# A change to a kernel

A Trainium2 kernel in raw Bass. Each change is traced through the code before it is run; then its result is given, and at the end why.

## The inputs

From the reference program:

~~~python
kernel_name = 'mk_adj_resnorm_d2_adj_r2_8b9ff2'
~~~

The reference program's inputs, by name, type and shape:

~~~text
x: float32 [128, 64, 384]
adj: bool [128, 64, 64]
L0_gnn_Wq: float32 [384, 384]
L0_gnn_bq: float32 [384]
L0_gnn_Wk: float32 [384, 384]
L0_gnn_bk: float32 [384]
L0_gnn_Wv: float32 [384, 384]
L0_gnn_bv: float32 [384]
L0_gnn_Wf: float32 [384, 384]
L0_gnn_bf: float32 [384]
L1_gnn_W: float32 [12, 384, 32]
L1_gnn_b: float32 [32]
L1_gnn_w_src: float32 [12, 32, 1]
L1_gnn_w_dst: float32 [12, 32, 1]
L1_gnn_H_w: float32 [384, 384]
L1_gnn_H_b: float32 [384]
~~~

## The kernel

This version passes the check below. Parts that the changes do not touch are left out, as marked.

~~~python
import numpy as np
import concourse.bass as bass
from concourse import mybir
from contextlib import ExitStack
def graph_attention_pair(nc, x_tok, x_feat, adj_nodes, wq, bq, wk, bk, wv, bv, wf, bf,
                         w1, b1, w_src, w_dst, hw_t, hb, out):
    F32, F32R, U8 = mybir.dt.float32, mybir.dt.float32r, mybir.dt.uint8
    ALU, ACT, AX = mybir.AluOpType, mybir.ActivationFunctionType, mybir.AxisListType
    P = 128
    TOKENS, D = x_tok.shape
    N = adj_nodes.shape[0]
    KT = D // P
    H0, DH0 = 6, 64
    H1, DH1 = 12, 32
    J0, J1 = H0 // 2, H1 // 2
    G = 2
    B = G * P // N
    C = G * P
    CHUNKS = TOKENS // C
    SCALE = float(DH0) ** -0.5
    NEG = 9000000000000000.0
    MASKED = -999.0
    ALPHA = 0.2
    EPS = 1e-5
    HEADS_PER_TILE = P // DH1
    LAST = 4
    CONSTS = 11
    BIAS_LOADS = 16 * (1 + 4 + P // DH1 + 1)
    BIAS0_READY = 7
    ROWS = 2 * HEADS_PER_TILE
    scratch = nc.dram_tensor("terms_scratch", (2, KT, ROWS, C), F32).ap()
    ctx = ExitStack()
    with ctx:
        def sb(name, shape, dt=F32):
            return ctx.enter_context(nc.sbuf_tensor(name, shape, dt))
        def pb(name):
            return ctx.enter_context(nc.psum_tensor(name, [P, 512], F32))
        def sem(name):
            return ctx.enter_context(nc.semaphore(name))
        W = {n: (sb(n + "_hi", [P, KT, D], F32R), sb(n + "_lo", [P, KT, D], F32R))
             for n in ("wq", "wk", "wv", "wf", "w1", "hw")}
        ident = sb("ident", [P, P])
        ones = sb("ones", [P, P])
        bq_col, bk_col, bv_col, hb_col = (sb(n, [P, KT]) for n in ("bq_col", "bk_col", "bv_col", "hb_col"))
        hb_half = sb("hb_half", [P, KT])
        b1_col, b1_neg, b1_neg1 = (sb(n, [P, 1]) for n in ("b1_col", "b1_neg", "b1_neg1"))
        bv_rep = sb("bv_rep", [P, KT, P])
        bias0 = sb("bias0", [P, D])
        bf_rep = sb("bf_rep", [P, D])
        w_terms = sb("w_terms", [P, KT, 32])
# ... lines 51 to 72 left out
        mv = [sb(f"mv{i}", [P, G, 2]) for i in range(2)]
        ve = [sb(f"ve{i}", [P, G]) for i in range(2)]
        rstd = [sb(f"rstd{i}", [P, G]) for i in range(2)]
        x1 = sb("x1", [P, G, D])
# ... lines 77 to 83 left out
        nbr = [sb(f"nbr{i}", [P, J1, C]) for i in range(2)]
        own_row = [sb(f"own_row{i}", [J1 * B, P]) for i in range(2)]
        own = sb("own", [P, J1 * B])
        a1 = sb("a1", [P, J1, C])
# ... lines 88 to 90 left out
        u = sb("u", [P, KT, C])
        z = sb("z", [P, KT, C])
        res = [sb(f"res{i}", [P, G, D]) for i in range(2)]
        warm = sb("warm", [P, 1])
        bank = [pb(f"bank{i}") for i in range(8)]
        s_const = sem("s_const")
        s_wload = [sem("s_wload0"), sem("s_wload1")]
        s_bias_load = sem("s_bias_load")
        s_terms_load = sem("s_terms_load")
        s_split = sem("s_split")
        s_prep = sem("s_prep")
        s_prep_mm = sem("s_prep_mm")
        s_x_in = [sem("s_x_in0"), sem("s_x_in1")]
        s_tok_in = [sem("s_tok_in0"), sem("s_tok_in1")]
        s_adj_in = [sem("s_adj_in0"), sem("s_adj_in1")]
        s_adj1_in = [sem("s_adj1_in0"), sem("s_adj1_in1")]
# ... lines 107 to 113 left out
        s_y, s_bn, s_mv, s_ve, s_rstd, s_x1 = (sem(n) for n in ("s_y", "s_bn", "s_mv", "s_ve", "s_rstd", "s_x1"))
        s_x1t, s_x1t_sb, s_x1h, s_x1l = (sem(n) for n in ("s_x1t", "s_x1t_sb", "s_x1h", "s_x1l"))
# ... lines 116 to 120 left out
            sem(n) for n in ("s_add1", "s_lrelu", "s_msk1", "s_max1", "s_sub1", "s_exp1", "s_sum1", "s_rec1", "s_p1a"))
        s_p1b, s_add1b, s_mean2, s_shift2, s_warm = (sem(n) for n in ("s_p1b", "s_add1b", "s_mean2", "s_shift2", "s_warm"))
        s_t1, s_t1_sb, s_t1b_sb, s_pv1, s_neg, s_el, s_u1, s_u2, s_gated, s_z, s_zt = (
            sem(n) for n in ("s_t1", "s_t1_sb", "s_t1b_sb", "s_pv1", "s_neg", "s_el", "s_u1", "s_u2", "s_gated", "s_z", "s_zt"))
        s_bn2, s_mv2, s_ve2, s_rstd2, s_res = (sem(n) for n in ("s_bn2", "s_mv2", "s_ve2", "s_rstd2", "s_res"))
        s_out = [sem("s_out0"), sem("s_out1")]
        stage_w = [t[:, :, :].rearrange("p j t -> p (j t)")[:, 0:KT * D].rearrange("p (k n) -> p k n", n=D) for t in nbr]
        wf_full = a1[:, :, :].rearrange("p j t -> p (j t)")[:, 0:KT * D].rearrange("p (k n) -> p k n", n=D)
        def head3(b):
            return b[:, 0:KT * P].rearrange("p (f t) -> p f t", t=P)
        def blocks(t):
            return t[:, :, :].rearrange("p j (b n) -> p (j b) n", n=N)
        def s0_all(i):
            return s0[i][:, :, :].rearrange("p g (c n) -> p (g c) n", n=N)
        def stat0_out(i, what):
            return st0[i][:, what, :, :].rearrange("p g c -> p (g c)")
        def stat0(i, what):
            return stat0_out(i, what).unsqueeze(2).broadcast_to([P, G * 2 * J0, N])
        HALF1 = J1 * B // 2
        def a1_part(part):
            return blocks(a1)[:, part * HALF1:(part + 1) * HALF1, :]
        def stat1_out(what, part):
            return st1[:, what, part * HALF1:(part + 1) * HALF1]
        def stat1(what, part):
            return stat1_out(what, part).unsqueeze(2).broadcast_to([P, HALF1, N])
        def own_part(part):
            return own[:, part * HALF1:(part + 1) * HALF1].unsqueeze(2).broadcast_to([P, HALF1, N])
        def nbr_part(i, part):
            return blocks(nbr[i])[:, part * HALF1:(part + 1) * HALF1, :]
        def p1_blocks(g, halves):
            for heads, bk in ((slice(0, 8), bank[4 + 2 * g]), (slice(8, H1), bank[5 + 2 * g])):
                n = heads.stop - heads.start
                for b in halves:
                    r = slice(b * N, (b + 1) * N)
                    yield p1T[r, g, heads, r], bk[r, 0:n * N].rearrange("p (h q) -> p h q", q=N)
        def upto(T, k, per, n):
            return T * per + (n - k * per)
        def wait(eng, s, T, on, k, per, n):
            if on(k):
                eng.wait_ge(s, upto(T, k, per, n))
        def last(T, on, *uses):
            return [(s, upto(T, k, per, n)) for s, k, per, n in uses if on(k)][:1]
        def wait_last(eng, T, on, *uses):
            for s, v in last(T, on, *uses):
                eng.wait_ge(s, v)
        def wait_apart(eng, *waits):
            values = [(s, v if isinstance(v, int) else eng.compute_val(v)) for s, v in waits]
            eng.wait_ge(s_const, CONSTS)
            for s, v in values:
                eng.wait_ge(s, v)
        def dma_count(sems, T, par, on, k, times=1):
            c = (par + k) % 2
            return [(sems[c], T * (8 * times) + (16 * times - 8 * times * (k + c)))] if on(k) else []
        def wait_dma(eng, sems, T, par, on, k, times=1):
            for s, v in dma_count(sems, T, par, on, k, times):
                eng.wait_ge(s, v)
        def steps(eng, step):
            first = LAST + 2
            end = CHUNKS - 1
            rounds = (end - first) // 2
            def exists(t):
                return lambda k: 0 <= t - k < CHUNKS
            for t in range(first):
                step(t, t % 2, exists(t))
            with eng.Fori(0, rounds) as i:
                for half in range(2):
                    step(i * 2 + (first + half), half, lambda k: True)
            for t in range(first + 2 * rounds, CHUNKS + LAST + 1):
                step(t, t % 2, exists(t))
        block = ctx.enter_context(nc.Block())
        @block.sync
        def _(sp):
            weights = (wq, wk, wv, wf, w1, hw_t)
            for n, w in enumerate(weights):
                if n >= 2:
                    sp.wait_ge(s_split, 2 * (n - 1))
                sp.dma_start(stage_w[n % 2], w.rearrange("(k p) n -> p k n", p=P)).then_inc(s_wload[n % 2], 16)
            sp.dma_start(wf_full, wf.rearrange("(k p) n -> p k n", p=P)).then_inc(s_bias_load, 16)
            for col, b in ((bq_col, bq), (bk_col, bk), (bv_col, bv), (hb_col, hb)):
                sp.dma_start(col[:, :], b.rearrange("(k p) -> p k", p=P), allow_slow_non_contiguous=True).then_inc(s_bias_load, 16)
            for q in range(HEADS_PER_TILE):
                sp.dma_start(b1_col[q * DH1:(q + 1) * DH1, :], b1.rearrange("(e o) -> e o", o=1), allow_slow_non_contiguous=True).then_inc(s_bias_load, 16)
            sp.dma_start(bf_rep[:, :], bf.rearrange("(o n) -> o n", o=1).broadcast_to([P, D])).then_inc(s_bias_load, 16)
            sp.wait_ge(s_const, CONSTS)
            for kind, w in enumerate((w_src, w_dst)):
                wr = w.rearrange("(f a) e -> a e f", a=HEADS_PER_TILE)
                for q in range(HEADS_PER_TILE):
                    c = kind * HEADS_PER_TILE + (q % 2) * 2 + q // 2
                    sp.dma_start(w_terms[q * DH1:(q + 1) * DH1, :, c], wr[q], allow_slow_non_contiguous=True).then_inc(s_terms_load, 16)
            def offset(T, k):
                return (T - k) * C
            def load(T, par, on, k):
                i = (par + k) % 2
                tok = offset(T, k)
                wait(sp, s_xl, T, on, k + 2, 1, 1)
                sp.dma_start(xt[i][:, :, :], x_feat.rearrange("(k p) t -> p k t", p=P)[:, :, bass.ds(tok, C)]).then_inc(s_x_in[i], 16)
                wait(sp, s_mask, T, on, k + 2, 1, 1)
                for half in range(2):
                    sp.dma_start(adj[i][half * N:(half + 1) * N, :], adj_nodes[:, bass.ds(tok, C)]).then_inc(s_adj_in[i], 16)
            def load_tokens(T, par, on, k):
                i, tok = (par + k) % 2, offset(T, k)
                wait(sp, s_xb, T, on, k + 2, 1, 1)
                sp.dma_start(xtok[i][:, :, :], x_tok[bass.ds(tok, C), :].rearrange("(g p) n -> p g n", p=P)
                             ).then_inc(s_tok_in[i], 16)
            def load_adj1(T, par, on, k):
                i, tok = (par + k) % 2, offset(T, k)
                wait(sp, s_no_edge, T, on, k + 2, 1, 1)
                for half in range(2):
                    sp.dma_start(adj1[i][half * N:(half + 1) * N, :],
                                 adj_nodes[:, bass.ds(tok, C)]).then_inc(s_adj1_in[i], 16)
            def exchange(T, par, on, k):
                i = (par + k) % 2
                wait(sp, s_add1, T, on, k + 2, 1, 1)
                wait(sp, s_add1b, T, on, k + 2, 1, 1)
                wait(sp, s_own_t, T, on, k + 2, 1, 1)
                wait(sp, s_terms_sb, T, on, k, 1, 1)
                for f in range(KT):
                    sp.dma_start(scratch[i, f], terms[32 * f:32 * f + ROWS, :]).then_inc(s_scratch, 16)
                wait(sp, s_scratch, T, on, k, 16 * KT, 16 * KT)
                for half in range(2):
                    sp.dma_start(own_row[i][:, half * N:(half + 1) * N],
                                 scratch[i, :, 2 * half:2 * half + 2].rearrange("f u (b n) -> f (u b) n", n=N)).then_inc(s_own_row, 16)
                for half in range(2):
                    r = HEADS_PER_TILE + 2 * half
                    sp.dma_start(nbr[i][half * N:(half + 1) * N, :, :].rearrange("p (f u) t -> p f (u t)", f=KT),
                                 scratch[i, :, r:r + 2].rearrange("f u t -> f (u t)").unsqueeze(0).broadcast_to([N, KT, 2 * C])
                                 ).then_inc(s_nbr, 16)
            def step(T, par, on):
                if not isinstance(T, int):
                    for k in (-2, -1, 2, 4):
                        sp.compute_val(offset(T, k))
                        for t in range(KT):
                            sp.compute_val(offset(T, k) * 4)
                    for per, n, k in ((1, 1, 0), (1, 1, 1), (2, 2, 4), (1, 1, 4), (1, 1, 2), (16 * KT, 16 * KT, 2)):
                        sp.compute_val(upto(T, k, per, n))
                if on(-2):
                    load(T, par, on, -2)
                if on(-1):
                    load_tokens(T, par, on, -1)
                if on(2):
                    load_adj1(T, par, on, 2)
                if on(4):
                    i, tok = par, offset(T, 4)
                    wait(sp, s_res, T, on, 4, 2, 2)
                    sp.dma_start(out[bass.ds(tok, C), :].rearrange("(g p) n -> p g n", p=P),
                                 res[i][:, :, :]).then_inc(s_out[i], 16)
                if on(2):
                    exchange(T, par, on, 2)
            for c in range(2):
                load(c - 2, c, lambda k: k == -2, -2)
            load_tokens(-1, 1, lambda k: k == -1, -1)
            steps(sp, step)
            for i in range(2):
                sp.wait_ge(s_out[i], 16 * CHUNKS // 2)
        @block.gpsimd
        def _(pool):
            pool.memset(ident[:, :], 0.0).then_inc(s_const, 1)
            pool.memset(ones[:, :], 1.0).then_inc(s_const, 1)
            pool.memset(masked_val[:, :], MASKED).then_inc(s_const, 1)
            pool.memset(w_terms[:, :, :], 0.0).then_inc(s_const, 1)
            pool.memset(power[:, :], -0.5).then_inc(s_const, 1)
            pool.memset(p0T[:, :, :, :], 0.0).then_inc(s_const, 1)
            pool.memset(p1T[:, :, :, :], 0.0).then_inc(s_const, 1)
            pool.memset(eps_first[:, :], EPS).then_inc(s_const, 1)
            pool.memset(eps_last[:, :], 4 * EPS).then_inc(s_const, 1)
            pool.memset(zero[:, :], 0.0).then_inc(s_const, 1)
            pool.wait_ge(s_const, CONSTS - 1)
            pool.affine_select(out=ident[:, :], in_=ident[:, :], compare_op=ALU.not_equal, fill=1.0, base=0,
                               pattern=[[-1, P]], channel_multiplier=1).then_inc(s_const, 1)
            pool.wait_ge(s_prep, BIAS0_READY)
            def input_low(T, par, on, k):
                i = (par + k) % 2
                wait(pool, s_xh, T, on, k, 1, 1)
                wait(pool, s_v, T, on, k + 2, 2, 2)
                pool.tensor_tensor(xl[i][:, :, :], xt[i][:, :, :], xh[i][:, :, :].bitcast(F32),
                                   ALU.subtract).then_inc(s_xl, 1)
            def inverse_std(T, on, k, s_moments, s_eps, s_done, n, eps):
                wait(pool, s_moments, T, on, k, 2, 2)
                pool.tensor_tensor(ve[n][:, :], mv[n][:, :, 1], eps, ALU.add).then_inc(s_eps, 1)
                wait(pool, s_eps, T, on, k, 1, 1)
                pool.tensor_tensor(rstd[n][:, :], ve[n][:, :], power[:, :], ALU.pow).then_inc(s_done, 1)
            def step(T, par, on):
                if on(3):
                    wait(pool, s_own, T, on, 3, 1, 1)
                    wait(pool, s_nbr, T, on, 3, 32, 32)
                    wait(pool, s_t1, T, on, 4, 2, 2)
                    pool.tensor_tensor(a1_part(1), nbr_part(1 - par, 1), own_part(1), ALU.add).then_inc(s_add1b, 1)
                if on(2):
                    wait(pool, s_x1t_sb, T, on, 2, 2, 2)
                    wait(pool, s_gate, T, on, 3, 3, 3)
                    pool.tensor_tensor(x1l[:, :, :], x1T[par][:, :, :], x1h[:, :, :].bitcast(F32), ALU.subtract).then_inc(s_x1l, 1)
                if on(3):
                    for part in range(2):
                        wait(pool, s_max1, T, on, 3, 2, part + 1)
                        pool.tensor_tensor(a1_part(part), a1_part(part), stat1(0, part), ALU.subtract).then_inc(s_sub1, 1)
                if on(-1):
                    input_low(T, par, on, -1)
                if on(0):
                    wait(pool, s_max0, T, on, 0, 1, 1)
                    pool.tensor_tensor(s0_all(par), s0_all(par), stat0(par, 0), ALU.subtract).then_inc(s_sub0, 1)
                if on(3):
                    wait(pool, s_rec1, T, on, 3, 2, 2)
                    pool.tensor_tensor(a1_part(1), a1_part(1), stat1(2, 1), ALU.mult).then_inc(s_p1b, 1)
                if on(4):
                    inverse_std(T, on, 4, s_mv2, s_ve2, s_rstd2, 1, eps_last[:, :])
                    wait(pool, s_rstd2, T, on, 4, 1, 1)
                    wait(pool, s_res, T, on, 5, 2, 2)
                    pool.tensor_tensor(ve[1][:, :], mv[1][:, :, 0], rstd[1][:, :], ALU.mult).then_inc(s_mean2, 1)
                    wait(pool, s_mean2, T, on, 4, 1, 1)
                    pool.tensor_tensor(shift[:, :], zero[:, :], ve[1][:, :], ALU.subtract).then_inc(s_shift2, 1)
                if on(0):
                    wait(pool, s_rec0, T, on, 0, 1, 1)
                    pool.tensor_tensor(s0_all(par), s0_all(par), stat0(par, 2), ALU.mult).then_inc(s_p0, 1)
                if on(1):
                    inverse_std(T, on, 1, s_mv, s_ve, s_rstd, 0, eps_first[:, :])
                if on(0):
                    wait_dma(pool, s_tok_in, T, par, on, 0)
                    wait(pool, s_y, T, on, 2, 2, 2)
                    pool.tensor_tensor(xb[par][:, :, :], xtok[par][:, :, :],
                                       bias0[:, :].unsqueeze(1).broadcast_to([P, G, D]), ALU.add).then_inc(s_xb, 1)
            input_low(-1, 1, lambda k: k == -1, -1)
            steps(pool, step)
        @block.scalar
        def _(act):
            act.wait_ge(s_const, CONSTS)
            act.activation(warm[:, :], ones[:, 0:1], ACT.Exp).then_inc(s_warm, 1)
            act.wait_ge(s_prep, BIAS0_READY)
            act.wait_ge(s_bias_load, BIAS_LOADS)
            def input_high(T, par, on, k):
                i = (par + k) % 2
                wait_dma(act, s_x_in, T, par, on, k)
                wait(act, s_v, T, on, k + 2, 2, 2)
                act.activation(xh[i][:, :, :], xt[i][:, :, :], ACT.Copy).then_inc(s_xh, 1)
            def exp1(T, on, part):
                wait(act, s_sub1, T, on, 3, 2, part + 1)
                act.activation(a1_part(part), a1_part(part), ACT.Exp).then_inc(s_exp1, 1)
            input_high(-1, 1, lambda k: k == -1, -1)
            def step(T, par, on):
                if on(4):
                    for g in range(G):
                        wait(act, s_pv1, T, on, 4, 2, g + 1)
                        wait(act, s_u1, T, on, 5, 2, 2)
                        act.activation(el[:, :, g * P:(g + 1) * P], head3(bank[2 + g]), ACT.Relu,
                                       bias=b1_neg[:, :], scale=-1.0).then_inc(s_neg, 1)
                    wait(act, s_neg, T, on, 4, 2, 2)
                    act.activation(el[:, :, :], el[:, :, :], ACT.Exp, scale=-1.0).then_inc(s_el, 1)
                if on(0):
                    for m in range(KT):
                        wait(act, s_qk, T, on, 0, 3, m + 1)
                        wait(act, s_s0, T, on, 1, 2, 2)
                        b = bank[m % 2]
                        act.activation(qT[:, m, :], b[:, 0:C], ACT.Identity, bias=bq_col[:, m:m + 1]).then_inc(s_qk_sb, 1)
                        act.activation(kT[:, m, :], b[:, C:2 * C], ACT.Identity, bias=bk_col[:, m:m + 1]).then_inc(s_qk_sb, 1)
                if on(2):
                    for g in range(G):
                        wait(act, s_x1t, T, on, 2, 2, g + 1)
                        wait(act, s_gate, T, on, 3, 3, 3)
                        act.activation(x1h[:, :, g * P:(g + 1) * P], head3(bank[2 + g]), ACT.Copy).then_inc(s_x1h, 1)
                    for g in range(G):
                        wait(act, s_z, T, on, 4, 1, 1)
                        act.activation(x1T[par][:, :, g * P:(g + 1) * P], head3(bank[2 + g]), ACT.Copy).then_inc(s_x1t_sb, 1)
                if on(1):
                    for g in range(G):
                        wait(act, s_t0, T, on, 1, 2, g + 1)
                        wait(act, s_pv0, T, on, 2, 2, g + 1)
                        for b in range(2):
                            r = slice(b * N, (b + 1) * N)
                            act.activation(p0T[r, g, :, r], bank[2 + g][r, 0:J0 * P].rearrange("p (h q) -> p h q", q=N),
                                           ACT.Copy).then_inc(s_t0_sb, 1)
                if on(0):
                    for g in range(G):
# ... lines 392 to 424 left out
                for m in range(KT):
                    if on(2):
                        wait(act, s_gate, T, on, 2, 3, m + 1)
                        wait(act, s_gated, T, on, 4, 1, 1)
                        act.activation(gate[par][:, m, :], bank[1 - m % 2][:, 0:C], ACT.Tanh,
                                       bias=hb_half[:, m:m + 1], scale=0.5).then_inc(s_gate_sb, 1)
                    if on(2) and m == 0:
                        wait(act, s_terms, T, on, 2, 1, 1)
                        wait(act, s_scratch, T, on, 3, 16 * KT, 16 * KT)
                        act.activation(terms[0:96, :], bank[3][0:96, 0:C], ACT.Copy).then_inc(s_terms_sb, 1)
                    if on(3) and m < G:
                        wait(act, s_t1, T, on, 3, 2, m + 1)
                        wait(act, s_pv1, T, on, 4, 2, m + 1)
                        for out_ap, in_ap in p1_blocks(m, (0, 1) if m == 0 else (0,)):
                            act.activation(out_ap, in_ap, ACT.Copy).then_inc((s_t1_sb, s_t1b_sb)[m], 1)
            steps(act, step)
        @block.vector
        def _(dve):
            for n, name in enumerate(W):
                hi, lo = W[name]
                dve.wait_ge(s_wload[n % 2], 16 * (n // 2 + 1))
                dve.tensor_copy(hi[:, :, :], stage_w[n % 2]).then_inc(s_split, 1)
                dve.wait_ge(s_split, 2 * n + 1)
                dve.tensor_tensor(lo[:, :, :], stage_w[n % 2], hi[:, :, :].bitcast(F32), ALU.subtract).then_inc(s_split, 1)
            dve.wait_ge(s_bias_load, BIAS_LOADS)
            dve.wait_ge(s_const, CONSTS)
            for k in range(KT):
                dve.tensor_scalar(bv_rep[:, k, :], ones[:, :], bv_col[:, k:k + 1], None, ALU.mult).then_inc(s_prep, 1)
            dve.tensor_scalar(hb_half[:, :], hb_col[:, :], 0.5, None, ALU.mult).then_inc(s_prep, 1)
            dve.tensor_scalar(b1_neg[:, :], b1_col[:, :], -1.0, None, ALU.mult).then_inc(s_prep, 1)
            dve.tensor_scalar(b1_neg1[:, :], b1_col[:, :], -1.0, -1.0, ALU.mult, ALU.add).then_inc(s_prep, 1)
            dve.wait_ge(s_prep_mm, 1)
            dve.tensor_tensor(bias0[:, :], bank[0][:, 0:D], bf_rep[:, :], ALU.add).then_inc(s_prep, 1)
            dve.wait_ge(s_prep, BIAS0_READY)
            def mask0(T, par, on, k):
                i = (par + k) % 2
                wait_dma(dve, s_adj_in, T, par, on, k, 2)
                wait(dve, s_s0_sb, T, on, k + 2, 2, 2)
                dve.tensor_scalar(bias_m[i][:, :], adj[i][:, :], 1.0, NEG, ALU.subtract, ALU.mult).then_inc(s_mask, 1)
            def residual(T, par, on, g):
                wait(dve, s_wf, T, on, 1, 2, g + 1)
                wait(dve, s_xb, T, on, 1, 1, 1)
                wait(dve, s_x1, T, on, 2, 2, 2)
                dve.tensor_tensor(y[:, g, :], bank[1 - g][:, 0:D], xb[1 - par][:, g, :], ALU.add).then_inc(s_y, 1)
            def step(T, par, on):
                if on(4):
                    for g in range(G):
# ... lines 472 to 474 left out
                        dve.scalar_tensor_tensor(u[:, :, g * P:(g + 1) * P], el[:, :, g * P:(g + 1) * P], b1_neg1[:, :],
                                                 head3(bank[2 + g]), ALU.add, ALU.max).then_inc(s_u1, 1)
                    wait(dve, s_u1, T, on, 4, 2, 2)
                    dve.scalar_tensor_tensor(u[:, :, :], u[:, :, :], b1_col[:, :], x1T[par][:, :, :],
                                             ALU.add, ALU.subtract).then_inc(s_u2, 1)
                if on(3):
                    wait_dma(dve, s_adj1_in, T, par, on, 3, 2)
                    wait(dve, s_msk1, T, on, 4, 2, 2)
                    dve.tensor_scalar(no_edge[:, :], adj1[1 - par][:, :], 0.0, None, ALU.is_equal).then_inc(s_no_edge, 1)
                    wait(dve, s_own_t, T, on, 3, 1, 1)
                    wait(dve, s_add1b, T, on, 4, 1, 1)
# ... lines 486 to 531 left out
                if on(3):
                    wait(dve, s_exp1, T, on, 3, 2, 2)
                    dve.tensor_reduce(stat1_out(1, 1), a1_part(1), AX.X, ALU.add).then_inc(s_sum1, 1)
                    for part in range(2):
                        wait(dve, s_sum1, T, on, 3, 2, part + 1)
# ... lines 537 to 546 left out
                if on(3):
                    wait(dve, s_rec1, T, on, 3, 2, 1)
                    dve.tensor_tensor(a1_part(0), a1_part(0), stat1(2, 0), ALU.mult).then_inc(s_p1a, 1)
                if on(1):
                    residual(T, par, on, 1)
                if on(0):
                    wait(dve, s_exp0, T, on, 0, 1, 1)
                    dve.tensor_reduce(stat0_out(par, 1), s0_all(par), AX.X, ALU.add).then_inc(s_sum0, 1)
                    wait(dve, s_sum0, T, on, 0, 1, 1)
                    dve.reciprocal(stat0_out(par, 2), stat0_out(par, 1)).then_inc(s_rec0, 1)
# ... lines 557 to 559 left out
                        dve.bn_stats(ln[0][:, g, :], y[:, g, :]).then_inc(s_bn, 1)
                    for g in range(G):
                        wait_apart(dve, *last(T, on, (s_bn, 1, 2, g + 1)))
                        dve.bn_aggr(mv[0][:, g, :], ln[0][:, g, :]).then_inc(s_mv, 1)
                if on(-1):
                    mask0(T, par, on, -1)
                if on(1):
                    wait(dve, s_rstd, T, on, 1, 1, 1)
                    wait(dve, s_x1t, T, on, 2, 2, 2)
                    for g in range(G):
                        dve.tensor_scalar(x1[:, g, :], y[:, g, :], mv[0][:, g, 0:1], rstd[0][:, g:g + 1],
                                          ALU.subtract, ALU.mult).then_inc(s_x1, 1)
                if on(3):
                    wait(dve, s_t1, T, on, 3, 2, 2)
                    wait(dve, s_pv1, T, on, 4, 2, 2)
                    for out_ap, in_ap in p1_blocks(1, (1,)):
                        dve.tensor_copy(out_ap, in_ap).then_inc(s_t1b_sb, 1)
            mask0(-1, 1, lambda k: k == -1, -1)
            steps(dve, step)
        @block.tensor
        def _(pe):
            pe.wait_ge(s_bias_load, BIAS_LOADS)
            pe.wait_ge(s_prep, KT)
            for k in range(KT):
                mm = pe.matmul(bank[0][:, 0:D], bv_rep[:, k, :], wf_full[:, k, :], start=(k == 0), stop=(k == KT - 1))
            mm.then_inc(s_prep_mm, 1)
            pe.wait_ge(s_split, 2 * len(W))
            pe.wait_ge(s_terms_load, 16 * 2 * HEADS_PER_TILE)
            pe.wait_ge(s_prep, BIAS0_READY)
            pe.wait_ge(s_const, CONSTS)
            def product(out_ap, left, right):
                for k in range(KT):
                    (lh, ll), (rh, rl) = left(k), right(k)
                    pe.matmul(out_ap, lh, rh, start=(k == 0), stop=False)
                    pe.matmul(out_ap, lh, rl, start=False, stop=False)
                    mm = pe.matmul(out_ap, ll, rh, start=False, stop=(k == KT - 1))
                return mm
            def weight(name, cols):
                return lambda k: tuple(w[:, k, cols] for w in W[name])
            def tokens(hi, lo, cols):
                return lambda k: (hi[:, k, cols], lo[:, k, cols])
            def step(T, par, on):
                prev = 1 - par
                for m in range(KT):
                    if on(0):
                        wait(pe, s_xl, T, on, 0, 1, 1)
                        if m == 0:
                            wait_last(pe, T, on, (s_gate_sb, 3, 3, 2), (s_y, 2, 2, 2), (s_v_sb, 1, 2, 2))
                        elif m == 1:
                            wait_last(pe, T, on, (s_gate_sb, 3, 3, 3), (s_y, 2, 2, 1), (s_v_sb, 1, 2, 1))
                        else:
                            wait(pe, s_qk_sb, T, on, 0, 6, 2)
                        fm = slice(m * P, (m + 1) * P)
                        b = bank[m % 2]
                        product(b[:, 0:C], weight("wq", fm), tokens(xh[par], xl[par], slice(0, C)))
                        product(b[:, C:2 * C], weight("wk", fm), tokens(xh[par], xl[par], slice(0, C))).then_inc(s_qk, 1)
                    if on(3) and m == 1:
                        wait(pe, s_own_row, T, on, 3, 32, 32)
                        wait(pe, s_t1b_sb, T, on, 4, 4, 4)
                        pe.matmul(bank[6][:, 0:J1 * B], own_row[prev][:, :], ident[0:J1 * B, 0:J1 * B],
                                  start=True, stop=True).then_inc(s_own_t, 1)
                if on(2):
                    for g in range(G):
                        wait(pe, s_x1, T, on, 2, 2, g + 1)
                        wait_last(pe, T, on, (s_u1, 4, 2, 2), (s_terms_sb, 3, 1, 1), (s_t0_sb, 2, 4, 2 * g + 2))
                        for f in range(KT):
                            mm = pe.transpose(bank[2 + g][:, f * P:(f + 1) * P], x1[:, g, f * P:(f + 1) * P], ident[:, :])
                        mm.then_inc(s_x1t, 1)
                for g in range(G):
                    if on(0):
                        if g == 0:
                            wait_last(pe, T, on, (s_t1_sb, 4, 4, 4), (s_s0_sb, 1, 2, 2))
                        wait(pe, s_qk_sb, T, on, 0, 6, 4 + 2 * g)
                        product(bank[1 - g][:, 0:D], tokens(xh[par], xl[par], slice(g * P, (g + 1) * P)),
                                weight("wv", slice(0, D))).then_inc(s_v, 1)
                    if on(1) and g == 0:
                        wait(pe, s_p0, T, on, 1, 1, 1)
                        for g0 in range(G):
                            wait(pe, s_x1t_sb, T, on, 2, 2, g0 + 1)
                            for j in range(J0):
                                mm = pe.transpose(bank[2 + g0][:, j * P:(j + 1) * P], s0[prev][:, g0, j * P:(j + 1) * P], ident[:, :])
                            mm.then_inc(s_t0, 1)
                if on(0):
                    for g in range(G):
                        for j in range(J0):
                            for b in range(2):
                                t = slice(g * P + b * N, g * P + (b + 1) * N)
                                for half in range(2):
                                    r = slice(half * DH0, (half + 1) * DH0)
                                    mm = pe.matmul(bank[4 + g][r, (2 * j + b) * N:(2 * j + b + 1) * N],
                                                   qT[r, j, t], kT[r, j, t], start=True, stop=True)
                        mm.then_inc(s_s0, 1)
                if on(1):
                    wait(pe, s_v_sb, T, on, 1, 2, 2)
                    for g in range(G):
# ... lines 655 to 657 left out
                        else:
                            wait_last(pe, T, on, (s_t1b_sb, 4, 4, 4), (s_cl, 2, 2, 2))
                        for head in range(H0):
                            for part in range(2):
                                r, c = (head % 2) * DH0 + part * 32, head * DH0 + part * 32
                                mm = pe.matmul(bank[6 + g][r:r + 32, head // 2 * P:(head // 2 + 1) * P],
                                               v[prev][:, g, c:c + 32], p0T[:, g, head, :], start=True, stop=True)
                        mm.then_inc(s_pv0, 1)
                if on(2):
                    wait(pe, s_x1l, T, on, 2, 1, 1)
                    for g in range(G):
                        wait_last(pe, T, on, (s_v_sb, 0, 2, g + 1), (s_gate_sb, 3, 3, 3 - g))
                        product(bank[1 - g][:, 0:D], tokens(x1h, x1l, slice(g * P, (g + 1) * P)),
                                weight("w1", slice(0, D))).then_inc(s_h, 1)
                if on(4):
                    wait(pe, s_z, T, on, 4, 1, 1)
                    for g in range(G):
                        wait_last(pe, T, on, (s_cl, 1, 2, g + 1), (s_own, 3, 1, 1), (s_t1b_sb, 4, 4, 4))
                        for f in range(KT):
                            mm = pe.transpose(bank[6 + g][:, f * P:(f + 1) * P], z[:, f, g * P:(g + 1) * P], ident[:, :])
                        mm.then_inc(s_zt, 1)
                if on(1):
                    for g in range(G):
                        wait(pe, s_cl, T, on, 1, 2, g + 1)
                        wait_last(pe, T, on, (s_h_sb, 2, 2, g + 1), (s_v_sb, 0, 2, g + 1))
                        product(bank[1 - g][:, 0:D], lambda j: (ch[:, g, j, :], cl[:, g, j, :]),
                                weight("wf", slice(0, D))).then_inc(s_wf, 1)
                if on(2):
                    for g in range(G):
                        wait(pe, s_h_sb, T, on, 2, 2, g + 1)
                        wait_last(pe, T, on, (s_t0_sb, 1, 4, 2 * g + 2), (s_x1t_sb, 2, 2, g + 1))
                        for f in range(KT):
                            mm = pe.transpose(bank[2 + g][:, f * P:(f + 1) * P], h[par][:, g, f * P:(f + 1) * P], ident[:, :])
                        mm.then_inc(s_ht, 1)
                for m in range(KT):
                    if on(2):
# ... lines 694 to 699 left out
                    if on(2) and m == 0:
                        wait(pe, s_th, T, on, 2, 2, 2)
                        for f in range(KT):
                            mm = pe.matmul(bank[3][32 * f:32 * f + 32, 0:C], w_terms[:, f, :], thT[:, f, :], start=True, stop=True)
                        mm.then_inc(s_terms, 1)
                    if on(3) and m < G:
                        g = m
# ... lines 707 to 712 left out
                        for j in range(J1):
                            mm = pe.transpose(bank[4 + 2 * g + j // 4][:, j % 4 * P:(j % 4 + 1) * P],
                                              a1[:, j, g * P:(g + 1) * P], ident[:, :])
                        mm.then_inc(s_t1, 1)
                if on(3):
                    for g in range(G):
                        wait(pe, (s_t1_sb, s_t1b_sb)[g], T, on, 3, 4, 4)
                        wait_last(pe, T, on, (s_th, 2, 2, 1) if g == 0 else (s_terms_sb, 2, 1, 1), (s_u1, 4, 2, 2))
                        for head in range(H1):
                            r = head % HEADS_PER_TILE * DH1
                            mm = pe.matmul(bank[2 + g][r:r + DH1, head // HEADS_PER_TILE * P:(head // HEADS_PER_TILE + 1) * P],
                                           h[prev][:, g, head * DH1:(head + 1) * DH1], p1T[:, g, head, :], start=True, stop=True)
                        mm.then_inc(s_pv1, 1)
            steps(pe, step)
INS = ("x_tok", "x_feat", "adj_nodes", "wq", "bq", "wk", "bk", "wv", "bv", "wf", "bf",
       "w1", "b1", "w_src", "w_dst", "hw_t", "hb")
def kernel(x, adj, L0_gnn_Wq, L0_gnn_bq, L0_gnn_Wk, L0_gnn_bk, L0_gnn_Wv, L0_gnn_bv, L0_gnn_Wf, L0_gnn_bf,
           L1_gnn_W, L1_gnn_b, L1_gnn_w_src, L1_gnn_w_dst, L1_gnn_H_w, L1_gnn_H_b):
    import concourse.bacc as bacc
    from concourse.bass_utils import run_bass_kernel_spmd
# ... lines 733 to 743 left out
    args = [nc.dram_tensor(n, a.shape, mybir.dt.from_np(a.dtype), kind="ExternalInput").ap() for n, a in arrays.items()]
    out = nc.dram_tensor("out", x_tok.shape, mybir.dt.float32, kind="ExternalOutput").ap()
# ... lines 746 to 749 left out
~~~

## The check

Each version is built for the chip and then run in the instruction-level simulator with its race detector on. The run must end, and the outputs must be finite and agree with the reference within bounds. A version can fail by a data race, a semaphore race, a deadlock, NaN or inf, wrong values, a read of memory that it has not written, or a refusal by the build. The simulator fills memory that was never written with NaN and refuses most reads of bytes that still belong to an earlier tile. The race detector takes semaphore waits and drains, with what follows from them, as order. Queue order serves between TensorE's matmuls and transposes, except in the row-tile case below; on another engine it does not order a compute instruction's write after an earlier compute instruction's read, whatever the distance. It also counts as data races, when nothing orders them, two engines on one PSUM bank and 32-partition quadrant, reads included; two matmuls from different row tiles of one tiling mode into one bank and quadrant; and two Pool instructions in which different Q7 cores both read or both write the same 16 partitions, the cores being counted from each operand's start partition. A wait on an engine's compute instruction covers its earlier compute instructions. Most reads of SBUF or PSUM bytes last written under another tensor's name are refused, padding included.

## Change 1, to the kernel above

~~~diff
--- before.py
+++ after.py
@@ -94,10 +94,10 @@
         warm = sb("warm", [P, 1])
         bank = [pb(f"bank{i}") for i in range(8)]
         s_const = sem("s_const")
-        s_wload = [sem("s_wload0"), sem("s_wload1")]
+        s_wload = [sem(f"s_wload_{n}") for n in W]
         s_bias_load = sem("s_bias_load")
         s_terms_load = sem("s_terms_load")
-        s_split = sem("s_split")
+        s_high, s_split = sem("s_high"), sem("s_split")
         s_prep = sem("s_prep")
         s_prep_mm = sem("s_prep_mm")
         s_x_in = [sem("s_x_in0"), sem("s_x_in1")]
@@ -124,8 +124,10 @@
             sem(n) for n in ("s_t1", "s_t1_sb", "s_t1b_sb", "s_pv1", "s_neg", "s_el", "s_u1", "s_u2", "s_gated", "s_z", "s_zt"))
         s_bn2, s_mv2, s_ve2, s_rstd2, s_res = (sem(n) for n in ("s_bn2", "s_mv2", "s_ve2", "s_rstd2", "s_res"))
         s_out = [sem("s_out0"), sem("s_out1")]
-        stage_w = [t[:, :, :].rearrange("p j t -> p (j t)")[:, 0:KT * D].rearrange("p (k n) -> p k n", n=D) for t in nbr]
-        wf_full = a1[:, :, :].rearrange("p j t -> p (j t)")[:, 0:KT * D].rearrange("p (k n) -> p k n", n=D)
+        stage_0, stage_1, wf_full = (t[:, :, :].rearrange("p j t -> p (j t)")[:, 0:KT * D].rearrange("p (k n) -> p k n", n=D)
+                                     for t in (*nbr, a1))
+        stages = {"wq": stage_0, "wk": stage_1, "wv": stage_0, "wf": wf_full, "w1": stage_1, "hw": stage_0}
+        ORDER = list(stages)
         def head3(b):
             return b[:, 0:KT * P].rearrange("p (f t) -> p f t", t=P)
         def blocks(t):
@@ -190,23 +192,23 @@
         block = ctx.enter_context(nc.Block())
         @block.sync
         def _(sp):
-            weights = (wq, wk, wv, wf, w1, hw_t)
-            for n, w in enumerate(weights):
-                if n >= 2:
-                    sp.wait_ge(s_split, 2 * (n - 1))
-                sp.dma_start(stage_w[n % 2], w.rearrange("(k p) n -> p k n", p=P)).then_inc(s_wload[n % 2], 16)
-            sp.dma_start(wf_full, wf.rearrange("(k p) n -> p k n", p=P)).then_inc(s_bias_load, 16)
-            for col, b in ((bq_col, bq), (bk_col, bk), (bv_col, bv), (hb_col, hb)):
-                sp.dma_start(col[:, :], b.rearrange("(k p) -> p k", p=P), allow_slow_non_contiguous=True).then_inc(s_bias_load, 16)
-            for q in range(HEADS_PER_TILE):
-                sp.dma_start(b1_col[q * DH1:(q + 1) * DH1, :], b1.rearrange("(e o) -> e o", o=1), allow_slow_non_contiguous=True).then_inc(s_bias_load, 16)
-            sp.dma_start(bf_rep[:, :], bf.rearrange("(o n) -> o n", o=1).broadcast_to([P, D])).then_inc(s_bias_load, 16)
-            sp.wait_ge(s_const, CONSTS)
-            for kind, w in enumerate((w_src, w_dst)):
-                wr = w.rearrange("(f a) e -> a e f", a=HEADS_PER_TILE)
+            def load_weight(n, source, after=None):
+                if after is not None:
+                    sp.wait_ge(s_split, after)
+                sp.dma_start(stages[ORDER[n]], source.rearrange("(k p) n -> p k n", p=P)).then_inc(s_wload[n], 16)
+            def load_biases():
+                for col, b in ((bq_col, bq), (bk_col, bk), (bv_col, bv), (hb_col, hb)):
+                    sp.dma_start(col[:, :], b.rearrange("(k p) -> p k", p=P), allow_slow_non_contiguous=True).then_inc(s_bias_load, 16)
                 for q in range(HEADS_PER_TILE):
-                    c = kind * HEADS_PER_TILE + (q % 2) * 2 + q // 2
-                    sp.dma_start(w_terms[q * DH1:(q + 1) * DH1, :, c], wr[q], allow_slow_non_contiguous=True).then_inc(s_terms_load, 16)
+                    sp.dma_start(b1_col[q * DH1:(q + 1) * DH1, :], b1.rearrange("(e o) -> e o", o=1), allow_slow_non_contiguous=True).then_inc(s_bias_load, 16)
+                sp.dma_start(bf_rep[:, :], bf.rearrange("(o n) -> o n", o=1).broadcast_to([P, D])).then_inc(s_bias_load, 16)
+            def load_terms():
+                sp.wait_ge(s_const, CONSTS)
+                for kind, w in enumerate((w_src, w_dst)):
+                    wr = w.rearrange("(f a) e -> a e f", a=HEADS_PER_TILE)
+                    for q in range(HEADS_PER_TILE):
+                        c = kind * HEADS_PER_TILE + (q % 2) * 2 + q // 2
+                        sp.dma_start(w_terms[q * DH1:(q + 1) * DH1, :, c], wr[q], allow_slow_non_contiguous=True).then_inc(s_terms_load, 16)
             def offset(T, k):
                 return (T - k) * C
             def load(T, par, on, k):
@@ -266,9 +268,17 @@
                                  res[i][:, :, :]).then_inc(s_out[i], 16)
                 if on(2):
                     exchange(T, par, on, 2)
-            for c in range(2):
-                load(c - 2, c, lambda k: k == -2, -2)
+            load_weight(0, wq)
+            load(-2, 0, lambda k: k == -2, -2)
+            load_weight(1, wk)
+            load_biases()
+            load_weight(3, wf)
+            load_weight(2, wv, after=1)
+            load(-1, 1, lambda k: k == -2, -2)
             load_tokens(-1, 1, lambda k: k == -1, -1)
+            load_weight(4, w1, after=2)
+            load_weight(5, hw_t, after=3)
+            load_terms()
             steps(sp, step)
             for i in range(2):
                 sp.wait_ge(s_out[i], 16 * CHUNKS // 2)
@@ -287,7 +297,6 @@
             pool.wait_ge(s_const, CONSTS - 1)
             pool.affine_select(out=ident[:, :], in_=ident[:, :], compare_op=ALU.not_equal, fill=1.0, base=0,
                                pattern=[[-1, P]], channel_multiplier=1).then_inc(s_const, 1)
-            pool.wait_ge(s_prep, BIAS0_READY)
             def input_low(T, par, on, k):
                 i = (par + k) % 2
                 wait(pool, s_xh, T, on, k, 1, 1)
@@ -335,6 +344,8 @@
                     inverse_std(T, on, 1, s_mv, s_ve, s_rstd, 0, eps_first[:, :])
                 if on(0):
                     wait_dma(pool, s_tok_in, T, par, on, 0)
+                    if not on(1):
+                        pool.wait_ge(s_prep, BIAS0_READY)
                     wait(pool, s_y, T, on, 2, 2, 2)
                     pool.tensor_tensor(xb[par][:, :, :], xtok[par][:, :, :],
                                        bias0[:, :].unsqueeze(1).broadcast_to([P, G, D]), ALU.add).then_inc(s_xb, 1)
@@ -343,9 +354,12 @@
         @block.scalar
         def _(act):
             act.wait_ge(s_const, CONSTS)
+            def high_half(n):
+                act.wait_ge(s_wload[n], 16)
+                act.activation(W[ORDER[n]][0][:, :, :], stages[ORDER[n]], ACT.Copy).then_inc(s_high, 1)
             act.activation(warm[:, :], ones[:, 0:1], ACT.Exp).then_inc(s_warm, 1)
-            act.wait_ge(s_prep, BIAS0_READY)
-            act.wait_ge(s_bias_load, BIAS_LOADS)
+            for n in range(2):
+                high_half(n)
             def input_high(T, par, on, k):
                 i = (par + k) % 2
                 wait_dma(act, s_x_in, T, par, on, k)
@@ -355,6 +369,10 @@
                 wait(act, s_sub1, T, on, 3, 2, part + 1)
                 act.activation(a1_part(part), a1_part(part), ACT.Exp).then_inc(s_exp1, 1)
             input_high(-1, 1, lambda k: k == -1, -1)
+            for n in range(2, len(ORDER)):
+                high_half(n)
+            act.wait_ge(s_bias_load, BIAS_LOADS)
+            act.wait_ge(s_prep, BIAS0_READY - 1)
             def step(T, par, on):
                 if on(4):
                     for g in range(G):
@@ -440,22 +458,10 @@
             steps(act, step)
         @block.vector
         def _(dve):
-            for n, name in enumerate(W):
-                hi, lo = W[name]
-                dve.wait_ge(s_wload[n % 2], 16 * (n // 2 + 1))
-                dve.tensor_copy(hi[:, :, :], stage_w[n % 2]).then_inc(s_split, 1)
-                dve.wait_ge(s_split, 2 * n + 1)
-                dve.tensor_tensor(lo[:, :, :], stage_w[n % 2], hi[:, :, :].bitcast(F32), ALU.subtract).then_inc(s_split, 1)
-            dve.wait_ge(s_bias_load, BIAS_LOADS)
-            dve.wait_ge(s_const, CONSTS)
-            for k in range(KT):
-                dve.tensor_scalar(bv_rep[:, k, :], ones[:, :], bv_col[:, k:k + 1], None, ALU.mult).then_inc(s_prep, 1)
-            dve.tensor_scalar(hb_half[:, :], hb_col[:, :], 0.5, None, ALU.mult).then_inc(s_prep, 1)
-            dve.tensor_scalar(b1_neg[:, :], b1_col[:, :], -1.0, None, ALU.mult).then_inc(s_prep, 1)
-            dve.tensor_scalar(b1_neg1[:, :], b1_col[:, :], -1.0, -1.0, ALU.mult, ALU.add).then_inc(s_prep, 1)
-            dve.wait_ge(s_prep_mm, 1)
-            dve.tensor_tensor(bias0[:, :], bank[0][:, 0:D], bf_rep[:, :], ALU.add).then_inc(s_prep, 1)
-            dve.wait_ge(s_prep, BIAS0_READY)
+            def low_half(n):
+                hi, lo = W[ORDER[n]]
+                dve.wait_ge(s_high, n + 1)
+                dve.tensor_tensor(lo[:, :, :], stages[ORDER[n]], hi[:, :, :].bitcast(F32), ALU.subtract).then_inc(s_split, 1)
             def mask0(T, par, on, k):
                 i = (par + k) % 2
                 wait_dma(dve, s_adj_in, T, par, on, k, 2)
@@ -563,30 +569,34 @@
                         dve.bn_aggr(mv[0][:, g, :], ln[0][:, g, :]).then_inc(s_mv, 1)
                 if on(-1):
                     mask0(T, par, on, -1)
-                if on(1):
-                    wait(dve, s_rstd, T, on, 1, 1, 1)
-                    wait(dve, s_x1t, T, on, 2, 2, 2)
-                    for g in range(G):
-                        dve.tensor_scalar(x1[:, g, :], y[:, g, :], mv[0][:, g, 0:1], rstd[0][:, g:g + 1],
-                                          ALU.subtract, ALU.mult).then_inc(s_x1, 1)
                 if on(3):
                     wait(dve, s_t1, T, on, 3, 2, 2)
                     wait(dve, s_pv1, T, on, 4, 2, 2)
                     for out_ap, in_ap in p1_blocks(1, (1,)):
                         dve.tensor_copy(out_ap, in_ap).then_inc(s_t1b_sb, 1)
+                if on(1):
+                    wait(dve, s_rstd, T, on, 1, 1, 1)
+                    wait(dve, s_x1t, T, on, 2, 2, 2)
+                    for g in range(G):
+                        dve.tensor_scalar(x1[:, g, :], y[:, g, :], mv[0][:, g, 0:1], rstd[0][:, g:g + 1],
+                                          ALU.subtract, ALU.mult).then_inc(s_x1, 1)
+            for n in range(2):
+                low_half(n)
+            dve.wait_ge(s_bias_load, BIAS_LOADS)
+            dve.wait_ge(s_const, CONSTS)
+            for k in range(KT):
+                dve.tensor_scalar(bv_rep[:, k, :], ones[:, :], bv_col[:, k:k + 1], None, ALU.mult).then_inc(s_prep, 1)
+            dve.tensor_scalar(hb_half[:, :], hb_col[:, :], 0.5, None, ALU.mult).then_inc(s_prep, 1)
+            dve.tensor_scalar(b1_neg[:, :], b1_col[:, :], -1.0, None, ALU.mult).then_inc(s_prep, 1)
+            dve.tensor_scalar(b1_neg1[:, :], b1_col[:, :], -1.0, -1.0, ALU.mult, ALU.add).then_inc(s_prep, 1)
             mask0(-1, 1, lambda k: k == -1, -1)
+            for n in range(2, len(ORDER)):
+                low_half(n)
+            dve.wait_ge(s_prep_mm, 1)
+            dve.tensor_tensor(bias0[:, :], bank[7][:, 0:D], bf_rep[:, :], ALU.add).then_inc(s_prep, 1)
             steps(dve, step)
         @block.tensor
         def _(pe):
-            pe.wait_ge(s_bias_load, BIAS_LOADS)
-            pe.wait_ge(s_prep, KT)
-            for k in range(KT):
-                mm = pe.matmul(bank[0][:, 0:D], bv_rep[:, k, :], wf_full[:, k, :], start=(k == 0), stop=(k == KT - 1))
-            mm.then_inc(s_prep_mm, 1)
-            pe.wait_ge(s_split, 2 * len(W))
-            pe.wait_ge(s_terms_load, 16 * 2 * HEADS_PER_TILE)
-            pe.wait_ge(s_prep, BIAS0_READY)
-            pe.wait_ge(s_const, CONSTS)
             def product(out_ap, left, right):
                 for k in range(KT):
                     (lh, ll), (rh, rl) = left(k), right(k)
@@ -598,10 +608,18 @@
                 return lambda k: tuple(w[:, k, cols] for w in W[name])
             def tokens(hi, lo, cols):
                 return lambda k: (hi[:, k, cols], lo[:, k, cols])
+            def bias_product():
+                pe.wait_ge(s_prep, KT)
+                pe.wait_ge(s_wload[ORDER.index("wf")], 16)
+                for k in range(KT):
+                    mm = pe.matmul(bank[7][:, 0:D], bv_rep[:, k, :], wf_full[:, k, :], start=(k == 0), stop=(k == KT - 1))
+                mm.then_inc(s_prep_mm, 1)
             def step(T, par, on):
                 prev = 1 - par
                 for m in range(KT):
                     if on(0):
+                        if not on(1):
+                            pe.wait_ge(s_split, 2)
                         wait(pe, s_xl, T, on, 0, 1, 1)
                         if m == 0:
                             wait_last(pe, T, on, (s_gate_sb, 3, 3, 2), (s_y, 2, 2, 2), (s_v_sb, 1, 2, 2))
@@ -627,6 +645,10 @@
                         mm.then_inc(s_x1t, 1)
                 for g in range(G):
                     if on(0):
+                        if not on(1):
+                            if g == 0:
+                                bias_product()
+                            pe.wait_ge(s_split, 3)
                         if g == 0:
                             wait_last(pe, T, on, (s_t1_sb, 4, 4, 4), (s_s0_sb, 1, 2, 2))
                         wait(pe, s_qk_sb, T, on, 0, 6, 4 + 2 * g)
@@ -664,6 +686,9 @@
                                                v[prev][:, g, c:c + 32], p0T[:, g, head, :], start=True, stop=True)
                         mm.then_inc(s_pv0, 1)
                 if on(2):
+                    if not on(3):
+                        pe.wait_ge(s_split, len(ORDER))
+                        pe.wait_ge(s_terms_load, 16 * 2 * HEADS_PER_TILE)
                     wait(pe, s_x1l, T, on, 2, 1, 1)
                     for g in range(G):
                         wait_last(pe, T, on, (s_v_sb, 0, 2, g + 1), (s_gate_sb, 3, 3, 3 - g))
@@ -677,6 +702,8 @@
                             mm = pe.transpose(bank[6 + g][:, f * P:(f + 1) * P], z[:, f, g * P:(g + 1) * P], ident[:, :])
                         mm.then_inc(s_zt, 1)
                 if on(1):
+                    if not on(2):
+                        pe.wait_ge(s_split, 4)
                     for g in range(G):
                         wait(pe, s_cl, T, on, 1, 2, g + 1)
                         wait_last(pe, T, on, (s_h_sb, 2, 2, g + 1), (s_v_sb, 0, 2, g + 1))
~~~

### Trace

1. Hunks in order.
- Semaphores: two `s_wload` entries become six, and `s_high` is added.
- Staging: `wf` gets its own stage in `a1`; `stage_0`/`stage_1` are `nbr[0]`/`nbr[1]`. `ORDER` is wq, wk, wv, wf, w1, hw.
- SP: loads split into `load_weight`, `load_biases` and `load_terms`; semaphores `s_wload[n]`, `s_bias_load`, `s_terms_load`.
- SP prologue: new order of weight, bias, input and token loads.
- Pool: the `s_prep` wait moves down before the first `xb` add.
- ACT: `high_half(n)` writes the high halves and increments `s_high`; the waits on `s_bias_load` and `s_prep` (now 6) move after six halves.
- DVE: `low_half(n)` replaces the split; prep work moves after `low_half(1)`; `bias0` reads `bank[7]`; the `x1` and p1T copy groups swap places in the step.
- PE: the prologue becomes `bias_product` on `bank[7]`; waits on `s_split` 2, 3, 4, 6 and on `s_terms_load` go into first steps.

2. Sizes and engine legality. KT = 3, because `BIAS0_READY = 7` equals KT + 3 + 1 and J0 = 3. `stage_0` covers 3*384 = 1152 floats of `nbr[0]`, which holds 6*256 = 1536. ACT reads fp32 SBUF and writes F32R SBUF, the same form as the printed `act.activation(xh[i]..., xt[i]..., ACT.Copy)`. The new DVE subtract has the old one's operands. No SBUF tensor is added, so space is unaffected.

3. Reuse of `stage_0`. SP writes wq, then waits `s_split` >= 1 before wv. Does that cover ACT's read too? `low_half(0)` waits `s_high` >= 1, which ACT raises on completing its read, and raises `s_split` itself to 1 after its own read. Both reads are covered. hw waits for 3, which is `low_half(2)`, after wv. `stage_1` takes w1 after 2, which is `low_half(1)`. Closed by the `after` values.

4. Individual load semaphores. Each `s_wload[n]` gets one DMA of 16, and each wait is for 16, so no partial sum of two DMAs can meet a wait. `s_high` is incremented by ACT alone and `s_split` by DVE alone. No semaphore race arises there.

5. Semaphore totals, beginning with `s_bias_load`. The constant is `BIAS_LOADS = 16 * (1 + 4 + P // DH1 + 1)`, with P // DH1 = 128 // 32 = 4, so 16 * 10 = 160. The diff has no hunk on that line; its first hunk starts at line 94, well below. In the earlier code the increments were: `wf_full` 1, columns 4, b1 4, `bf_rep` 1, ten DMAs, 160. Both sides agreed.

6. The same count after the change. `load_biases()` issues the four columns, then `for q in range(HEADS_PER_TILE)`, which sits at the indent of `for col`, thus four DMAs and not sixteen, then `bf_rep`: 4 + 4 + 1 = 9 DMAs, 144. `load_weight(3, wf)` ends with `.then_inc(s_wload[n], 16)`, so the wf load goes to `s_wload[3]` and no longer to `s_bias_load`. Is there another increment of `s_bias_load`? `load_biases` is called once. `load_terms` raises `s_terms_load`. `load`, `load_tokens`, `load_adj1`, `exchange` and the SP step raise other semaphores. No other printed line raises it. The total stays 144.

7. Who waits for 160. DVE: `low_half(0)`, `low_half(1)`, then `dve.wait_ge(s_bias_load, BIAS_LOADS)`. ACT: after `high_half(5)`, `act.wait_ge(s_bias_load, BIAS_LOADS)`. The Trainium skill's DMA page says a completed DMA with increment 16 adds exactly 16 in all, so nine DMAs cannot give more than 144. DVE never passes.

8. How the rest stops. `s_split` halts at 2. SP passes `after=1` and `after=2`, then stands at `s_split` >= 3 before hw. ACT does halves 0 and 1, `input_high(-1)`, and halves 2, 3 and 4 as wv, wf and w1 arrive, then waits on `s_wload[5]`, which is never loaded. PE passes `s_split` >= 2 and, after `s_xl`, does the m = 0 and m = 1 products; at m = 2 it waits for `s_qk_sb`, which ACT cannot give. Pool does `input_low(-1)` and stands at `s_max0`. All five are blocked.

9. Could a race be met before that stall? The accesses that run are few. wf goes into `a1`, which nobody else touches yet. PE reads wq and wk halves after `s_split` >= 2, which covers `s_high` >= 2 through `low_half(1)`. ACT writes `xh[0]` after the x load's count, Pool reads it after `s_xh`, and PE reads `xh`/`xl` after `s_xl`. The products use banks 0 and 1, which no other engine has touched; `bias_product` on bank 7 has not been reached. The x load for slot 1 goes to `xt[1]`, not `xt[0]`. Nothing unordered runs before the stop.

10. Remaining places, briefly. The `bias0` evacuation of bank 7 would wait `s_prep_mm`. PE's first p·v step writes bank 7 only with p0T of a later step, after DVE work that follows `bias0`. The first exchange into `nbr[0]` follows `s_terms_sb`, whose PE source waits `s_split` >= 6. Swapping the p1T and `x1` groups leaves their printed waits with them. Some lines of kernel and step are left out, but they cannot matter to a stall in the prologue.

11. Weighing. The only fault found is certain on every schedule: `s_bias_load` ends at 144 against waits of 160. DVE stands before its prep work, and the other engines run dry behind it. No race, NaN or refusal is met sooner in the printed lines. The forecast is a deadlock before the first step completes.

Verdict before the run: it deadlocks (chance of passing: 2 in 100).

### Result

The version deadlocked.

~~~text
DeadlockException: Deadlock detected!
simulate(): machine quiescent with 44 timeline(s) still parked — deadlock:
  core 0 I-1907: parked on SemWait { wait: SyncWait { sync_type: semaphore, id: 107, ant_name: Some("s_bias_load"), wait_mode: sem_ge_imm, wait_value: Some(160), wait_reg: None }, receive_overhead_ns: 11 }
  core 0 I-3172: parked on SemWait { wait: SyncWait { sync_type: semaphore, id: 127, ant_name: Some("s_qk_sb"), wait_mode: sem_ge_imm, wait_value: Some(2), wait_reg: None }, receive_overhead_ns: 29 }
~~~

## Trying a fix

Steps 5 to 7 of the trace found this fault. I-1907 is parked on `s_bias_load` for 160, `BIAS_LOADS`, while nine DMAs give 144; I-3172 is PE's wait for `s_qk_sb` at 2, starved behind it. The constant must drop the `wf` load, now counted by `s_wload[3]`, for both waiting engines.

~~~diff
--- before.py
+++ after.py
@@ -26,5 +26,5 @@
     LAST = 4
     CONSTS = 11
-    BIAS_LOADS = 16 * (1 + 4 + P // DH1 + 1)
+    BIAS_LOADS = 16 * (4 + P // DH1 + 1)
     BIAS0_READY = 7
     ROWS = 2 * HEADS_PER_TILE
~~~

`BIAS_LOADS` becomes 16 * 9 = 144, the full count of `load_biases()`, so DVE and ACT pass only once every bias has landed. `bias_product` still waits for `wf` on `s_wload[3]`. The risk is a fault that the stall hid, in the bank 7 hand-over or in the swapped `x1` and p1T groups. The printed waits order the bank through `s_prep_mm`, `s_rec0` and `s_p0`, so a pass is likely; left-out lines keep some doubt. Chance of passing: 86 in 100.

The patched version passed the check.

The run confirms that 144 is the count both waits need, and that nothing hidden behind the stall fails the check; the patched version was not run on a chip. The patch cures the fault and gives up no part of the change. The printed code shows no other place to mend. The swapped `x1` and p1T groups passed only together with the rest, so no run tested that hunk alone.

## Why change 1 failed

A wait for at least a fixed count passes only if the increments on that semaphore reach it. The awaited and supplied totals come from the code's counts, with the Trainium skill's DMA page for the 16 that each completed DMA adds. Before the change the wf load was one of the ten DMAs that raised `s_bias_load`, so the supplied total equalled the awaited 160. A chip would hang too, since no increment can lift the semaphore to 160.

The trace in hindsight. Steps 5 to 7 decided it. Two steps hold false words.

Step 8 says Pool "stands at `s_max0`". In step 0 Pool comes first to `input_low(T, par, on, -1)`, whose wait on `s_xh` is for 2, and ACT has given only 1. Pool stands there, still blocked.

Step 9 says wf goes into `a1`, "which nobody else touches yet". ACT reads it in `high_half(3)`, after `s_wload[3]` reaches 16, so the access is ordered.

The result confirms the PE stop at `s_qk_sb` and that no race is reported first. The removed PE wait on `s_const` was not examined. Before the first use of `ident` it is covered through `s_prep` >= 3, which DVE raises only after its own `s_const` wait; the patched version passed without that PE wait.

To carry over. When a change moves one DMA's increment to another semaphore, recount every increment left on the old semaphore against the constant its waiters use, even if the diff does not touch that constant.
